# A change to a kernel

A Trainium2 kernel in raw Bass. Each change is traced through the code before it is run; then its result is given, and at the end why.

## The inputs

From the reference program:

~~~python
kernel_name = 'mk_metaformer_d1_conv_nchw2048_r4_c02cf1'
_drawn_inputs = setup_inputs
def setup_inputs(seed: int=0):
    np.random.seed(seed)
    _w = jnp.asarray
    def _rec_inputs():
        import jax
        import jax.numpy as jnp
        _gk = jax.random.key(seed)
        x = -0.0002221 + 1 * jax.random.normal(jax.random.fold_in(_gk, 1), (16, 512, 24, 8), jnp.float32)
        return x
    x = _rec_inputs()
    def _L0_conv_setup():
        import jax, jax.numpy as jnp
        from jax import lax
        import numpy as np
        B, C, H, W = (16, 512, 24, 8)
        CR = C // 8
        key = jax.random.key(seed)
        k1, k2, k3, k4 = jax.random.split(key, 4)
        x = jax.random.normal(k1, (B, C, H, W), dtype=jnp.float32)
        fc1_w = jax.random.normal(k2, (CR, C), dtype=jnp.float32) * (1.0 / np.sqrt(C))
        fc2_w = jax.random.normal(k3, (C, CR), dtype=jnp.float32) * (1.0 / np.sqrt(CR))
        sa_w = jax.random.normal(k4, (1, 2, 7, 7), dtype=jnp.float32) * 0.1
        return {'x': x, 'fc1_w': fc1_w, 'fc2_w': fc2_w, 'sa_w': sa_w}
    _L0_conv_all = _L0_conv_setup()
    _L0_conv_in = {k: v for k, v in _L0_conv_all.items() if k in ('fc1_w', 'fc2_w', 'sa_w')}
    del _L0_conv_all
    def _L0_ffn_setup():
        import jax, jax.numpy as jnp
        import numpy as np
        EPS = 1e-05
        def _bitlinear(x, w):
            rms = jax.lax.rsqrt(jnp.maximum(jnp.mean(w * w), EPS))
            w_quant = jnp.clip(jnp.round(w * rms), -1.0, 1.0) / rms
            w_quant = jax.lax.stop_gradient(w_quant - w) + w
            scale = 127.0 / jnp.maximum(jnp.max(jnp.abs(x), axis=-1, keepdims=True), EPS)
            x_quant = jnp.clip(jnp.round(x * scale), -128.0, 127.0) / scale
            x_quant = jax.lax.stop_gradient(x_quant - x) + x
            return jnp.einsum('bsd,fd->bsf', x_quant, w_quant)
        key = jax.random.key(seed)
        k1, k2, k3 = jax.random.split(key, 3)
        n_embd, d_ff = (512, 2048)
        B, S = (4, 512)
        x = jax.random.normal(k1, (B, S, n_embd), dtype=jnp.float32)
        w1 = jax.random.normal(k2, (d_ff, n_embd), dtype=jnp.float32) * 0.02
        w2 = jax.random.normal(k3, (n_embd, d_ff), dtype=jnp.float32) * 0.02
        return {'x': x, 'w1': w1, 'w2': w2}
    _L0_ffn_all = _L0_ffn_setup()
    _L0_ffn_in = {k: v for k, v in _L0_ffn_all.items() if k in ('w1', 'w2')}
    del _L0_ffn_all
    return {'x': x, 'L0_conv_fc1_w': _L0_conv_in['fc1_w'], 'L0_conv_fc2_w': _L0_conv_in['fc2_w'], 'L0_conv_sa_w': _L0_conv_in['sa_w'], 'L0_ffn_w1': _L0_ffn_in['w1'], 'L0_ffn_w2': _L0_ffn_in['w2']}
def setup_inputs(seed=0):
    import zlib
    import numpy as np
    out = dict(_drawn_inputs(seed))
    spreads = {}
    factors = {}
    for name, (base, spread) in spreads.items():
        noise = np.random.default_rng([zlib.crc32(name.encode()), seed]).standard_normal(out[name].shape)
        drawn = base * np.exp(spread * noise) if base else spread * noise
        out[name] = jnp.asarray(drawn.astype(out[name].dtype))
    for name, factor in factors.items():
        out[name] = (out[name] * factor).astype(out[name].dtype)
    return out
~~~

## The kernel

This version passes the check below. Parts that the changes do not touch are left out, as marked.

~~~python
import concourse.bass as bass
from concourse import mybir
from contextlib import ExitStack
def metaformer_kernel(nc, x, fc1_w, fc2_w, sa_w, w1, w2, out):
    f32, f16, bf16 = mybir.dt.float32, mybir.dt.float16, mybir.dt.bfloat16
    ALU, ACT, AX = mybir.AluOpType, mybir.ActivationFunctionType, mybir.AxisListType
    B, C, H, W = x.shape
    F = w1.shape[0]
    J = fc1_w.shape[0]
    KS = sa_w.shape[2]
    HALO = KS // 2
    P = 128
    IMG = H * W
    TOK = 2 * IMG
    NT = TOK // P
    NC = C // P
    NF = F // P
    FB = F // 512
    NP = B // 2
    ROWS = P // W
    SPLIT = IMG - P
    EPS = 1e-5
    LN_EPS1, LN_EPS2 = 1e-6, 1e-5
    F16_ZERO = 1536.0
    MAGIC = 1.5 * 2 ** 23 + 0x6600
    x_v = x.rearrange("b (k p) h w -> b p k (h w)", p=P)
    out_v = out.rearrange("b (k p) h w -> b p k (h w)", p=P)
    ctx = ExitStack()
    with ctx:
        def sb(name, shape, dt=f32):
            return ctx.enter_context(nc.sbuf_tensor(name, shape, dt))
        def pb(name, shape, dt=f32):
            return ctx.enter_context(nc.psum_tensor(name, shape, dt))
        def sem(name):
            return ctx.enter_context(nc.semaphore(name))
        w1_room = sb("w1_room", [P, NF * C])
        w1_raw = w1_room[:, :].rearrange("p (k c) -> p k c", c=C)
        w2_raw = sb("w2_raw", [P, NC, F])
        w1T = sb("w1T", [P, NC, F], f16)
        w2T = sb("w2T", [P, NF, C], f16)
        fc1_raw = sb("fc1_raw", [J, C])
        fc2_raw = sb("fc2_raw", [P, NC, J])
        fc1T = sb("fc1T", [P, NC, J])
        fc2T = sb("fc2T", [J, C])
        w_sq = sb("w_sq", [P, 2, 4])
        w_sum = sb("w_sum", [P, 2])
        w_ms = sb("w_ms", [P, 2])
        w_rms = sb("w_rms", [P, 2])
        w_unit = sb("w_unit", [P, 2])
        inv_n = sb("inv_n", [P, P])
        half_pow = sb("half_pow", [P, NT])
        id32 = sb("id32", [P, P])
        id16 = sb("id16", [P, P], f16)
        idb = sb("idb", [P, P], bf16)
        TAPS = KS * W
        DIAG0 = P
        diagonal = sb("diagonal", [TAPS, DIAG0 + TAPS + P], bf16)
        taps_rev = sb("taps_rev", [TAPS, 2, W])
        taps = sb("taps", [TAPS, 2, W])
        taps_r1 = sb("taps_r1", [TAPS, 2, W])
        taps_split = sb("taps_split", [TAPS, 3, 2, W], bf16)
        band = sb("band", [P, 3, 2, 3 * ROWS, W], bf16)
        band_mid = sb("band_mid", [P, 3, 2, ROWS, W], bf16)
        img_pick = sb("img_pick", [6, TOK], bf16)
        x_in = [sb(f"x_in{i}", [P, NC, TOK]) for i in range(2)]
        xt = [sb(f"xt{i}", [P, NT, C]) for i in range(2)]
        v1 = sb("v1", [P, NT, C])
        pv = [sb(f"pv{i}", [P, NT, C]) for i in range(2)]
        t = [sb(f"t{i}", [P, NT, C]) for i in range(2)]
        cen = [sb(f"cen{i}", [P, C]) for i in range(2)]
        xq = [sb(f"xq{i}", [P, NT, NC, P], f16) for i in range(2)]
        GSTEP = F + 8
        g = [w1_room[:, i * GSTEP:i * GSTEP + F] for i in range(2)]
        g_eps = [w1_room[:, i * GSTEP + F:i * GSTEP + F + 1] for i in range(2)]
        g16 = [w2_raw[:, 0, i * F // 2:(i + 1) * F // 2].bitcast(f16) for i in range(2)]
        hq = [sb(f"hq{i}", [P, NF, P], f16) for i in range(2)]
        res = [sb(f"res{i}", [P, C]) for i in range(2)]
        out_sb = [w1_room[:, 2 * GSTEP + i * NC * TOK:2 * GSTEP + (i + 1) * NC * TOK].rearrange("p (k t) -> p k t", k=NC)
                  for i in range(2)]
        junk = sb("junk", [P, F], bf16)
        junk_v = sb("junk_v", [P, F], bf16)
        junk_p = sb("junk_p", [P, C], bf16)
        junk_m = sb("junk_m", [P, 2, IMG], bf16)
        sharp_bias = sb("sharp_bias", [P, 1])
        st1 = sb("st1", [P, NT, 6])
        mv1 = sb("mv1", [P, NT, 2])
        minus_mean = sb("minus_mean", [P, NT])
        ve1 = sb("ve1", [P, NT])
        rs1 = sb("rs1", [P, NT])
        pooled = sb("pooled", [P, NC, 4])
        conv_sum = sb("conv_sum", [P, NT])
        hid_r = sb("hid_r", [J, 4])
        hid = sb("hid", [J, 2])
        ca_tanh = sb("ca_tanh", [P, NC, 2])
        ca = sb("ca", [P, NC, 2, 3])
        caT = sb("caT", [6, C], bf16)
        ch_stat = [sb(f"ch_stat{i}", [P, NT, 2, 3]) for i in range(2)]
        sg_tanh = [sb(f"sg_tanh{i}", [P, NT]) for i in range(2)]
        sg = [sb(f"sg{i}", [P, NT]) for i in range(2)]
        st2 = sb("st2", [P, 6])
        mv2 = [sb(f"mv2_{i}", [P, 2]) for i in range(2)]
        ve2 = sb("ve2", [P, 1])
        rs2 = [sb(f"rs2_{i}", [P, 1]) for i in range(2)]
        amax1 = sb("amax1", [P, 1])
        lim1 = sb("lim1", [P, 1])
        rec1 = sb("rec1", [P, 1])
        q1 = [sb(f"q1_{i}", [P, 1]) for i in range(2)]
        s1 = [sb(f"s1_{i}", [P, NT]) for i in range(2)]
        amax2 = sb("amax2", [P, 2])
        lim127 = sb("lim127", [P, 1])
        q2 = [sb(f"q2_{i}", [P, 1]) for i in range(2)]
        s2 = [sb(f"s2_{i}", [P, 1]) for i in range(3)]
        ps_h = [pb(f"ps_h{i}", [P, 512]) for i in range(2)]
        ps_t = [pb(f"ps_t{i}", [P, 1024], f16) for i in range(2)]
        ps_o = pb("ps_o", [P, 512])
        front = [pb(f"front{i}", [P, 512]) for i in range(2)]
        small = pb("small", [P, 512])
        front16 = [b[:, :].bitcast(f16) for b in front]
        h_start = [ps_h[0][:, :], ps_h[1][:, :], ps_h[0][:, :], ps_h[1][:, :]]
        h_loop = [ps_h[0][:, :], ps_h[1][:, :], ps_t[0][:, :].bitcast(f32), ps_t[1][:, :].bitcast(f32)]
        fc1_ps = small[0:J, 16:20]
        fc2_ps = small[:, 32:32 + 2 * NC].rearrange("p (k i) -> p k i", i=2)
        conv_ps = small[:, 48:48 + 3 * NT].rearrange("p (o j) -> p o j", j=3)
        ms_ps = ps_o[:, 4 * P - 2:4 * P]
        ROW_COLS = 3 * 2 * W
        BAND_ROWS = ROWS + 2 * HALO
        PER_BANK = 512 // ROW_COLS
        band_ps = [(0, PER_BANK, ps_h[0][:, 0:PER_BANK * ROW_COLS]),
                   (PER_BANK, PER_BANK, ps_h[1][:, 0:PER_BANK * ROW_COLS]),
                   (2 * PER_BANK, BAND_ROWS - 2 * PER_BANK,
                    small[:, 256:256 + (BAND_ROWS - 2 * PER_BANK) * ROW_COLS])]
        caT_ps = small[:, 128:128 + C // 2].bitcast(bf16)
        x_loaded = [sem(f"x_loaded{i}") for i in range(2)]
        w1_loaded = [sem(f"w1_loaded{i}") for i in range(4)]
        w2_loaded = [sem(f"w2_loaded{i}") for i in range(4)]
        fc_loaded = sem("fc_loaded")
        taps_loaded = sem("taps_loaded")
        out_stored = [sem(f"out_stored{i}") for i in range(2)]
        consts_ready = sem("consts_ready")
        masks_ready = sem("masks_ready")
        taps_zeroed = sem("taps_zeroed")
        band_zeroed = sem("band_zeroed")
        fc_turned = sem("fc_turned")
        fc_ready = sem("fc_ready")
        taps_turned = sem("taps_turned")
        taps_ready = sem("taps_ready")
        w_clipped = sem("w_clipped")
        band_placed = sem("band_placed")
        band_ready = sem("band_ready")
        squares_done = sem("squares_done")
        w_sum_ready = sem("w_sum_ready")
        ms_ready = sem("ms_ready")
        w_ms_ready = sem("w_ms_ready")
        w_rms_ready = sem("w_rms_ready")
        w_even_rounded = sem("w_even_rounded")
        w_odd_rounded = sem("w_odd_rounded")
        w_turned = sem("w_turned")
        w_copied_s = sem("w_copied_s")
        w_copied_v = sem("w_copied_v")
        w_unit_ready = sem("w_unit_ready")
        vector_step = sem("vector_step")
        pool_step = sem("pool_step")
# ... lines 163 to 171 left out
        fc1_done = sem("fc1_done")
        hid_ready = sem("hid_ready")
        fc2_done = sem("fc2_done")
        ca_tanh_ready = sem("ca_tanh_ready")
        ca_ready = sem("ca_ready")
        ca_turned = sem("ca_turned")
        caT_ready = sem("caT_ready")
        ca_spread = sem("ca_spread")
        scaled = sem("scaled")
# ... lines 181 to 204 left out
            def __init__(self, c):
                self.c, self.par = c, c % 2
            def at(self, k, more=0):
                return k * self.c + more
            def half(self, k, more=0):
                return k * (self.c // 2) + more
            def plus(self, d):
                return Pair(self.c + d)
        class Tile:
            def __init__(self, pair, s):
                self.pair, self.s = pair.plus(s // NT), s % NT
                self.par = (self.pair.par * NT + self.s) % 2
                self.third = self.s % 3
            def at(self, k=1, more=0):
                return self.pair.at(NT * k, self.s * k + more)
            def turns(self, more=0):
                return 16 * (self.at() // 2 + 1 + more)
        SQUARES_BY_VECTOR = [(2,), (2, 3)]
        BY_VECTOR = [(1, 3), (1, 5)]
        BY_SCALAR = [[n for n in range(8) if n not in BY_VECTOR[k]] for k in range(2)]
        def copied(k, n):
            for semaphore, banks in ((w_copied_v, BY_VECTOR), (w_copied_s, BY_SCALAR)):
                if n in banks[k]:
                    return semaphore, k * len(banks[0]) + banks[k].index(n) + 1
        def wait(eng, semaphore, value):
            if value > 0:
                eng.wait_ge(semaphore, value)
        def weight_block(k, n, m):
            return (m // 2, 2 * n + m % 2) if k == 0 else (n // 2, n % 2 * 8 + m)
        def weight_dst(k, n):
            if k == 0:
                return w1T[:, :, 2 * n * P:(2 * n + 2) * P]
            return w2T[:, n % 2 * 8:(n % 2 + 1) * 8, tile_cols(n // 2)]
        def weight_src(k, n):
            return ps_t[n % 2][:, :].rearrange("p (a b) -> p a b", b=2 * P if k == 0 else P)
        def quarter(k, raw, i):
            return raw[:, 4 * i:4 * i + 4, :] if k == 0 else raw[:, i, :]
        OUT_BANK, V1_BANK, XQ_BANK, X_BANK, CA_BANK = [0, 1, 0], [1, 0, 0, 0], [1, 1, 0], [0, 1, 1], [0, 1, 1]
        def wait_all(eng, pairs):
            for semaphore, value in pairs:
                wait(eng, semaphore, value)
        def low_halves(ap):
            return ap.bitcast(f16).rearrange("p (c two) -> p c two", two=2)[:, :, 0]
        def high_words(ap):
            return ap.bitcast(bf16).rearrange("p (n j two) -> p n j two", j=3, two=2)[:, :, :, 1]
        def tile_cols(s):
            return slice(s * P, (s + 1) * P)
        @block.sync
        def _(sp):
            def load_x(pair):
                wait(sp, x_turned, pair.at(NT, -NT))
                for i in range(2):
                    sp.dma_start(x_in[pair.par][:, :, i * IMG:(i + 1) * IMG],
                                 x_v[pair.at(2, i)]).then_inc(x_loaded[pair.par], 16)
            def store_out(pair):
                for i in range(2):
                    wait(sp, out_ready, pair.at(NT, 2 + i))
                    sp.dma_start(out_v[pair.at(2, i)], out_sb[pair.par][:, :, i * IMG:(i + 1) * IMG]).then_inc(out_stored[pair.par], 16)
            for par in range(2):
                sp.sem_inc(out_stored[par], 32)
# ... lines 265 to 279 left out
            def turn_h(tile):
                wait(sp, o_done, tile.at(1, -1))
                for half in range(2):
                    wait(sp, g16_ready, tile.at(2, half + 1))
                    sp.dma_start_transpose(hq[tile.par][:, half * NF // 2:(half + 1) * NF // 2, :],
                                           g16[tile.par][:, half * F // 2:(half + 1) * F // 2]
                                           ).then_inc(h_turned[tile.par][half], 16)
# ... lines 287 to 292 left out
                    load_x(Pair(c + 3))
                turn_h(Tile(Pair(c), 2))
                if c < NP - 1:
                    turn_h(Tile(Pair(c + 1), 0))
            store_out(Pair(NP - 1))
            for par in range(2):
                sp.wait_ge(out_stored[par], 32 * NP // 2 + 32)
        @block.gpsimd
        def _(pool):
            made = [0]
            def step(ins):
                made[0] += 1
                ins.then_inc(pool_step, 1)
            pool.memset(taps_rev[:, :, :], 0.0).then_inc(taps_zeroed, 1)
            for m in (id32, id16, idb):
                step(pool.memset(m[:, :], 0.0))
            step(pool.memset(diagonal[:, :], 0.0))
            step(pool.memset(img_pick[:, :], 1.0))
            step(pool.memset(half_pow[:, :], -0.5))
            pool.wait_ge(pool_step, made[0])
            for m in (id32, id16, idb):
                pool.affine_select(out=m[:, :], in_=m[:, :], compare_op=ALU.not_equal, fill=1.0, base=0,
                                   pattern=[[-1, P]], channel_multiplier=1).then_inc(consts_ready, 1)
            pool.affine_select(out=diagonal[:, :], in_=diagonal[:, :], compare_op=ALU.not_equal, fill=1.0,
                               base=-DIAG0, pattern=[[1, DIAG0 + TAPS + P]],
                               channel_multiplier=-1).then_inc(consts_ready, 1)
            pool.affine_select(out=img_pick[:, 0:IMG], in_=img_pick[:, 0:IMG], compare_op=ALU.is_ge, fill=0.0,
                               base=2, pattern=[[0, IMG]], channel_multiplier=-1).then_inc(consts_ready, 1)
            pool.affine_select(out=img_pick[:, IMG:TOK], in_=img_pick[:, IMG:TOK], compare_op=ALU.is_ge, fill=0.0,
                               base=-3, pattern=[[0, IMG]], channel_multiplier=1).then_inc(consts_ready, 1)
            pool.memset(band[:, :, :, :, :], 0.0).then_inc(band_zeroed, 1)
            pool.memset(band_mid[:, :, :, :, :], 0.0).then_inc(band_zeroed, 1)
            def weight_rms(k):
                pool.wait_ge(w_ms_ready, k + 1)
                pool.tensor_tensor(w_rms[:, k:k + 1], w_ms[:, k:k + 1], half_pow[:, 0:1], ALU.pow).then_inc(w_rms_ready, 1)
            def round_weights(k, raw):
                pool.wait_ge(w_rms_ready, k + 1)
                for i in (1, 3):
                    part = quarter(k, raw, i)
                    pool.tensor_scalar(part, part, w_rms[:, k:k + 1], MAGIC, ALU.mult, ALU.add).then_inc(w_odd_rounded, 1)
            class Chain:
                def __init__(self, done):
                    self.done = done
                def mark(self, ins):
                    self.done += 1
                    ins.then_inc(pool_step, 1)
                def link(self, ins):
                    self.mark(ins)
                    pool.wait_ge(pool_step, self.done)
            chain = Chain(made[0])
            def rstd(out_ap, tmp, var, eps, n, signal):
                chain.link(pool.tensor_scalar(tmp, var, eps, 1.0, ALU.add, ALU.mult))
                pool.tensor_tensor(out_ap, tmp, half_pow[:, 0:n], ALU.pow).then_inc(signal, 1)
            def normalise1(pair, *tiles):
                cols = slice(tiles[0], tiles[-1] + 1)
                wait(pool, stats1_ready, pair.at(NT, tiles[-1] + 1))
                chain.link(pool.tensor_scalar(ve1[:, cols], mv1[:, cols, 1], LN_EPS1, 1.0, ALU.add, ALU.mult))
                chain.mark(pool.tensor_tensor(rs1[:, cols], ve1[:, cols], half_pow[:, cols], ALU.pow))
                chain.link(pool.tensor_scalar(minus_mean[:, cols], mv1[:, cols, 0], -1.0, 0.0, ALU.mult, ALU.add))
                wait(pool, v1_turned, pair.at(NC))
                wait(pool, scaled, pair.at(NT))
                for s in tiles:
                    pool.tensor_scalar(v1[:, s, :], xt[pair.par][:, s, :], minus_mean[:, s:s + 1], rs1[:, s:s + 1],
                                       ALU.add, ALU.mult).then_inc(normed, 1)
            def rstd2(tile):
                wait(pool, stats2_ready, tile.at(1, 1))
                wait(pool, q1_ready, tile.at(1, -1))
                rstd(rs2[tile.par][:, :], ve2[:, :], mv2[tile.par][:, 1:2], LN_EPS2, 1, rs2_ready)
            def round_x(tile):
                wait(pool, q1_ready, tile.at(1, 1))
                c = cen[tile.par]
                pool.tensor_scalar(c[:, :], c[:, :], q1[tile.par][:, 0:1], MAGIC, ALU.mult, ALU.add).then_inc(cen_rounded, 1)
                if tile.at() == 0:
                    pool.wait_ge(w_unit_ready, 1)
                wait(pool, g_ready, tile.at(FB, FB - NT * FB))
                pool.tensor_scalar(s1[tile.pair.par][:, tile.s:tile.s + 1], lim1[:, :], w_unit[:, 0:1], 1.0,
                                   ALU.mult, ALU.mult).then_inc(s1_ready, 1)
            def round_g(tile):
                wait(pool, q2_ready, tile.at(1, 1))
                for half in range(2):
                    part = g[tile.par][:, half * F // 2:(half + 1) * F // 2]
                    pool.tensor_scalar(part, part, q2[tile.par][:, 0:1], MAGIC, ALU.mult, ALU.add).then_inc(g_rounded, 1)
                if tile.at() == 0:
                    pool.wait_ge(w_unit_ready, 2)
                wait(pool, res_ready, tile.at(1, -2))
                pool.tensor_scalar(s2[tile.third][:, :], lim127[:, :], w_unit[:, 1:2], 1.0,
                                   ALU.mult, ALU.mult).then_inc(s2_ready, 1)
# ... lines 380 to 394 left out
            def body(pair, attend, normalise, turn):
                for s in range(NT):
                    if normalise:
                        rstd2(Tile(pair.plus(1), s))
                        round_x(Tile(pair.plus(1), s))
                    if turn and s == NT - 1:
                        normalise1(pair.plus(3), 0, 1)
                    if normalise or s < NT - 2:
                        round_g(Tile(pair, s + 2))
                if turn:
                    normalise1(pair.plus(3), 2)
# ... lines 406 to 408 left out
        def _(act):
            for i in range(2):
                act.dma_start(x_in[0][:, :, i * IMG:(i + 1) * IMG], x_v[i]).then_inc(x_loaded[0], 16)
            act.dma_start(fc1_raw[:, :], fc1_w).then_inc(fc_loaded, 16)
            act.dma_start(fc2_raw[:, :, :], fc2_w.rearrange("(k p) j -> p k j", p=P)).then_inc(fc_loaded, 16)
            def copy(out_ap, in_ap, signal, func=ACT.Copy, **more):
                act.activation(out_ap, in_ap, func, **more).then_inc(signal, 1)
            def copy_x(tile, bank):
                wait(act, x_turned, tile.at(1, 1))
                wait(act, q1_ready, tile.at(1, 1 - 2 * NT))
                copy(xt[tile.pair.par][:, tile.s, :], front[bank][:, :], xt_ready)
            def token_mean(pair, k, bank):
                wait(act, max_ready, pair.at(NC, k + 1))
                if k == 0:
                    wait(act, fc1_done, pair.at(1))
                for i in range(2):
                    wait(act, mean_ready, pair.at(2 * NC, 2 * k + i - 1))
                    copy(junk_m[:, i, :], front[bank][:, i * IMG:(i + 1) * IMG], mean_ready, scale=1.0 / IMG,
                         accum_out=pooled[:, k, 2 + i:3 + i])
            def gate_channels(pair):
                wait(act, fc2_done, pair.at(1, 1))
                wait(act, ca_ready, pair.at(1))
                copy(ca_tanh[:, :, :], fc2_ps, ca_tanh_ready, ACT.Tanh, scale=0.5)
            def copy_caT(pair):
                wait(act, ca_turned, pair.at(1, 1))
                wait(act, ca_spread, pair.at(NT))
                copy(caT[:, :], caT_ps[0:6, :], caT_ready)
            def sum_channels(tile):
                wait(act, scaled, tile.at(1, 1))
                wait(act, stat_ready, tile.pair.at(1, -1))
                wait(act, summed, tile.at())
                copy(junk_p[:, :], pv[tile.pair.par][:, tile.s, :], summed, scale=1.0 / C,
                     accum_out=ch_stat[tile.pair.par][:, tile.s, 0, 0:1])
            def gate_tokens(pair):
                wait(act, conv_sum_ready, pair.at(1, 1))
                copy(sg_tanh[pair.par][:, :], conv_sum[:, :], sg_tanh_ready, ACT.Tanh, scale=0.5)
            def copy_xq(tile, bank):
                wait(act, xq_turned, tile.at(1, 1))
                wait(act, h_done, tile.at(FB, FB - NT * FB))
                copy(xq[tile.pair.par][:, tile.s, :, :],
                     front16[bank][:, 0:C].rearrange("p (k q) -> p k q", k=NC), xq_ready, bias=-F16_ZERO)
            def gelu(tile, gate=None, banks=h_loop, blocks=range(FB)):
                wait(act, s1_ready, tile.at(1, 1))
                for b in blocks:
                    if b == 0 and gate:
                        gate_tokens(gate)
                    wait(act, h_done, tile.at(FB, b + 1))
                    copy(g[tile.par][:, b * 512:(b + 1) * 512], banks[b], g_ready, ACT.Gelu,
                         scale=s1[tile.pair.par][:, tile.s:tile.s + 1])
            def pack_g(tile, out_tile=None, out_bank=None, halves=range(2)):
                if tile.at() < 2:
                    act.wait_ge(w_turned, 10)
                for half in halves:
                    cols = slice(half * F // 2, (half + 1) * F // 2)
                    wait(act, g_rounded, tile.at(2, half + 1))
                    wait(act, h_turned[tile.par][half], tile.turns(-1))
                    copy(g16[tile.par][:, cols], low_halves(g[tile.par][:, cols]), g16_ready, bias=-F16_ZERO)
                    if half == 0 and out_tile:
                        copy_out(out_tile, out_bank)
            def copy_out(tile, bank):
                wait(act, res_turned, tile.at(1, 1))
                wait(act, out_stored[tile.pair.par], tile.pair.half(32, 32))
                copy(out_sb[tile.pair.par][:, :, tile_cols(tile.s)],
                     front[bank][:, :].rearrange("p (k q) -> p k q", k=NC), out_ready)
            def squares(k, raw, loaded, turns):
                for turn in turns:
                    i = [i for i in range(4) if i not in SQUARES_BY_VECTOR[k]][turn]
                    act.wait_ge(loaded[i], 16)
                    wait(act, squares_done, 3 * k + turn)
                    dst = junk[:, :].rearrange("p (a b) -> p a b", b=C) if k == 0 else junk[:, :]
                    copy(dst, quarter(k, raw, i), squares_done, ACT.Square, accum_out=w_sq[:, k, i:i + 1])
            def copy_weights(k, banks):
                for n in banks:
                    act.wait_ge(w_turned, 8 * k + n + 1)
                    copy(weight_dst(k, n), weight_src(k, n), w_copied_s, ACT.Tanh, scale=16.0,
                         bias=sharp_bias[:, 0:1])
            pair0, pair1, pair2 = Pair(0), Pair(1), Pair(2)
            for s in range(NT):
                copy_x(Tile(pair0, s), s % 2)
            act.wait_ge(fc_turned, 1)
            copy(fc1T[:, :, :], ps_o[:, 0:NC * J].rearrange("p (k j) -> p k j", k=NC), fc_ready)
            act.wait_ge(fc_turned, 2)
            copy(fc2T[:, :], front[1][0:J, :], fc_ready)
            for k in range(NC):
                token_mean(pair0, k, k % 2)
            squares(0, w1_raw, w1_loaded, (0, 1))
            gate_channels(pair0)
            squares(0, w1_raw, w1_loaded, (2,))
            copy_caT(pair0)
            for s in range(NT):
                sum_channels(Tile(pair0, s))
            for s in range(NT):
                copy_x(Tile(pair1, s), (s + 1) % 2)
            act.wait_ge(masks_ready, 2)
            copy_weights(0, (0, 2))
            gate_tokens(pair0)
            copy_weights(0, (4, 5, 6, 7))
            squares(1, w2_raw, w2_loaded, (0,))
            copy_xq(Tile(pair0, 0), 0)
            token_mean(pair1, 0, 1)
            squares(1, w2_raw, w2_loaded, (1,))
            gelu(Tile(pair0, 0), None, h_start, (0, 1))
            token_mean(pair1, 1, 1)
# ... lines 512 to 579 left out
        def _(dve):
            class Chain:
                def __init__(self):
                    self.done = 0
                def link(self, ins):
                    self.done += 1
                    ins.then_inc(vector_step, 1)
                    self.wait()
                def mark(self, ins):
                    self.done += 1
                    ins.then_inc(vector_step, 1)
                def wait(self):
                    dve.wait_ge(vector_step, self.done)
            chain = Chain()
            link = chain.link
            def stats1(pair, *tiles):
                channel_stats(pair, *tiles)
                aggregate(pair, *tiles)
            def channel_stats(pair, *tiles):
                for s in tiles:
                    wait(dve, xt_ready, pair.at(NT, s + 1))
                    chain.mark(dve.bn_stats(st1[:, s, :], xt[pair.par][:, s, :]))
            def aggregate(pair, *tiles):
                chain.wait()
                wait(dve, normed, pair.at(NT))
                for s in tiles:
                    dve.bn_aggr(mv1[:, s, :], st1[:, s, :]).then_inc(stats1_ready, 1)
            def token_max(pair, k, bank):
                wait(dve, v1_turned, pair.at(NC, k + 1))
                if k == 0:
                    wait(dve, fc1_done, pair.at(1))
                dve.tensor_reduce(pooled[:, k, 0:2], front[bank][:, 0:TOK].rearrange("p (i t) -> p i t", i=2),
                                  AX.X, ALU.max).then_inc(max_ready, 1)
            def hidden(pair):
                wait(dve, fc1_done, pair.at(1, 1))
                wait(dve, fc2_done, pair.at(1))
                link(dve.tensor_scalar(hid_r[:, :], fc1_ps, 0.0, None, ALU.max))
                dve.tensor_tensor(hid[:, :], hid_r[:, 0:2], hid_r[:, 2:4], ALU.add).then_inc(hid_ready, 1)
            def split_gate(pair):
                wait(dve, ca_tanh_ready, pair.at(1, 1))
                wait(dve, ca_turned, pair.at(1))
                parts = ca[:, :, :, :].rearrange("p k i j -> p (k i) j")
                heads = high_words(ca[:, :, :, :].rearrange("p k i j -> p (k i j)"))
                link(dve.tensor_scalar(parts[:, :, 0], ca_tanh[:, :, :].rearrange("p k i -> p (k i)"), 0.5, 0.5,
                                       ALU.mult, ALU.add))
                link(dve.tensor_tensor(parts[:, :, 1], parts[:, :, 0], heads[:, :, 0], ALU.subtract))
                dve.tensor_tensor(parts[:, :, 2], parts[:, :, 1], heads[:, :, 1], ALU.subtract).then_inc(ca_ready, 1)
            def scale_channels(tile, bank):
                wait(dve, ca_spread, tile.at(1, 1))
                wait(dve, normed, tile.at(1, 1))
                dve.tensor_tensor_reduce(out=pv[tile.pair.par][:, tile.s, :], in0=v1[:, tile.s, :],
                                         in1=front[bank][:, :], scale=1.0, scalar=-3.0e38, op0=ALU.mult,
                                         op1=ALU.max, accum_out=ch_stat[tile.pair.par][:, tile.s, 1, 0:1]
                                         ).then_inc(scaled, 1)
            def split_stats(pair):
                wait(dve, summed, pair.at(NT, NT))
                wait(dve, scaled, pair.at(NT, NT))
                wait(dve, conv_done, pair.at(1))
                flat = ch_stat[pair.par][:, :, :, :]
                parts = flat.rearrange("p s c j -> p (s c) j")
                heads = high_words(flat.rearrange("p s c j -> p (s c j)"))
                link(dve.tensor_tensor(parts[:, :, 1], parts[:, :, 0], heads[:, :, 0], ALU.subtract))
                dve.tensor_tensor(parts[:, :, 2], parts[:, :, 1], heads[:, :, 1], ALU.subtract).then_inc(stat_ready, 1)
            def sum_conv(pair):
                wait(dve, conv_done, pair.at(1, 1))
                wait(dve, sg_tanh_ready, pair.at(1))
                dve.tensor_reduce(conv_sum[:, :], conv_ps, AX.X, ALU.add).then_inc(conv_sum_ready, 1)
            def token_gate(pair):
                wait(dve, sg_tanh_ready, pair.at(1, 1))
                link(dve.tensor_scalar(sg[pair.par][:, :], sg_tanh[pair.par][:, :], 0.5, 0.5, ALU.mult, ALU.add))
            def add_attention(tile):
                par, s = tile.pair.par, tile.s
                t_tile = t[par][:, s, :]
                wait(dve, scaled, tile.at(1, 1))
                wait(dve, xt_ready, tile.at(1, 1))
                wait(dve, res_ready, tile.at(1, 1 - 2 * NT))
                link(dve.scalar_tensor_tensor(t_tile, pv[par][:, s, :], sg[par][:, s:s + 1],
                                              xt[par][:, s, :], ALU.mult, ALU.add))
                link(dve.bn_stats(st2[:, :], t_tile))
                wait(dve, rs2_ready, tile.at(1, -1))
                dve.bn_aggr(mv2[tile.par][:, :], st2[:, :]).then_inc(stats2_ready, 1)
# ... lines 661 to 673 left out
            def hidden_max(tile, i):
                wait(dve, g_ready, tile.at(FB, (i + 1) * FB // 2))
                if tile.at() < 2:
                    dve.wait_ge(eps_ready, 2)
                first = tile.par * GSTEP
                chain.mark(dve.tensor_reduce(amax2[:, i:i + 1],
                                             w1_room[:, first + i * F // 2:first + (i + 1) * F // 2 + i], AX.X,
                                             ALU.max, apply_absolute_value=True))
            def hidden_scale(tile):
                chain.wait()
                wait(dve, s2_ready, tile.at())
                link(dve.tensor_scalar(lim127[:, :], amax2[:, 0:1], amax2[:, 1:2], 1.0 / 127.0, ALU.max, ALU.mult))
                wait(dve, g_rounded, tile.at(2, -2))
                dve.reciprocal(q2[tile.par][:, :], lim127[:, :]).then_inc(q2_ready, 1)
            def add_ffn(tile):
                wait(dve, o_done, tile.at(1, 1))
                wait(dve, s2_ready, tile.at(1, 1))
                dve.scalar_tensor_tensor(res[tile.par][:, :], ps_o[:, :], s2[tile.third][:, 0:1],
                                         t[tile.pair.par][:, tile.s, :], ALU.mult, ALU.add).then_inc(res_ready, 1)
            def squares(k, raw, loaded):
                for i in SQUARES_BY_VECTOR[k]:
                    dve.wait_ge(loaded[i], 16)
                    part = quarter(k, raw, i)
                    dst = junk_v[:, :].rearrange("p (a b) -> p a b", b=C) if k == 0 else junk_v[:, :]
                    link(dve.tensor_tensor_reduce(out=dst, in0=part, in1=part, scale=1.0, scalar=0.0, op0=ALU.mult,
                                                  op1=ALU.add, accum_out=w_sq[:, k, i:i + 1]))
            def weight_sum(k):
                dve.wait_ge(squares_done, 3 + 2 * k)
                dve.tensor_reduce(w_sum[:, k:k + 1], w_sq[:, k, :], AX.X, ALU.add).then_inc(w_sum_ready, 1)
            def weight_floor(k):
                dve.wait_ge(ms_ready, k + 1)
                dve.tensor_scalar(w_ms[:, k:k + 1], ms_ps[:, k:k + 1], EPS, None, ALU.max).then_inc(w_ms_ready, 1)
            def round_weights(k, raw):
                dve.wait_ge(w_rms_ready, k + 1)
                for i in (0, 2):
                    part = quarter(k, raw, i)
                    dve.tensor_scalar(part, part, w_rms[:, k:k + 1], MAGIC, ALU.mult, ALU.add).then_inc(w_even_rounded, 1)
                if k == 1:
                    dve.reciprocal(w_unit[:, k:k + 1], w_rms[:, k:k + 1]).then_inc(w_unit_ready, 1)
                    return
                link(dve.reciprocal(w_unit[:, k:k + 1], w_rms[:, k:k + 1]))
                dve.tensor_scalar(w_unit[:, k:k + 1], w_unit[:, k:k + 1], 1.0 / 127.0, None,
                                  ALU.mult).then_inc(w_unit_ready, 1)
            def copy_weights(k, banks):
                for n in banks:
                    dve.wait_ge(w_turned, 8 * k + n + 1)
                    dst = weight_dst(k, n)
                    dve.tensor_scalar(dst, weight_src(k, n), F16_ZERO - 1, F16_ZERO + 1, ALU.max,
                                      ALU.min).then_inc(w_clipped, 1)
                    dve.wait_ge(w_clipped, copied(k, n)[1])
                    dve.tensor_scalar(dst, dst, -F16_ZERO, None, ALU.add).then_inc(w_copied_v, 1)
            def make_taps():
                dve.wait_ge(taps_loaded, 16 * W)
                for w in range(W):
                    dve.tensor_copy(taps[:, :, w], taps_rev[:, :, W - 1 - w]).then_inc(taps_turned, 1)
                dve.wait_ge(taps_turned, W)
                link(dve.tensor_copy(taps_split[:, 0], taps[:, :, :]))
                link(dve.tensor_tensor(taps_r1[:, :, :], taps[:, :, :], taps_split[:, 0], ALU.subtract))
                link(dve.tensor_copy(taps_split[:, 1], taps_r1[:, :, :]))
                dve.tensor_tensor(taps_split[:, 2], taps_r1[:, :, :], taps_split[:, 1],
                                  ALU.subtract).then_inc(taps_ready, 1)
            def make_bands():
                dve.wait_ge(band_zeroed, 2)
                dve.wait_ge(band_placed, 1)
                band_v = band[:, :, :, :, :].rearrange("p j c r w -> p (j c) r w")
                mid_v = band_mid[:, :, :, :, :].rearrange("p j c r w -> p (j c) r w")
                for row, n, src in band_ps:
                    first = ROWS - HALO + row
                    link(dve.tensor_copy(band_v[:, :, first:first + n, :],
                                         src.rearrange("p (r jc w) -> p jc r w", r=n, w=W)))
                for lo, hi, parts in ((0, H - ROWS, slice(0, SPLIT)), (H - ROWS, ROWS, slice(SPLIT, P))):
                    dve.tensor_copy(mid_v[parts, :, lo:hi, :],
                                    band_v[parts, :, ROWS + lo:ROWS + hi, :]).then_inc(band_ready, 1)
            dve.memset(inv_n[:, :], 1.0 / (F * C)).then_inc(masks_ready, 1)
            dve.memset(sharp_bias[:, :], -16.0 * F16_ZERO).then_inc(masks_ready, 1)
# ... lines 749 to 865 left out
        def _(pe):
            def turn_x(tile, bank, freed):
                wait(pe, x_loaded[tile.pair.par], tile.pair.half(32, 32))
                wait_all(pe, freed)
                for k in range(NC):
                    last = pe.transpose(front[bank][:, tile_cols(k)], x_in[tile.pair.par][:, k, tile_cols(tile.s)],
                                        id32[:, :])
                last.then_inc(x_turned, 1)
                return [(xt_ready, tile.at(1, 1))]
            def turn_v1(pair, k, bank, freed):
                wait(pe, normed, pair.at(NT, NT))
                wait_all(pe, freed)
                for s in range(NT):
                    last = pe.transpose(front[bank][:, tile_cols(s)], v1[:, s, tile_cols(k)], id32[:, :])
                last.then_inc(v1_turned, 1)
                return [(mean_ready, pair.at(2 * NC, 2 * k + 2))]
            def fc1(pair):
                wait(pe, max_ready, pair.at(NC, NC))
                wait(pe, mean_ready, pair.at(2 * NC, 2 * NC))
                wait(pe, conv_sum_ready, pair.at(1))
                for k in range(NC):
                    last = pe.matmul(fc1_ps, fc1T[:, k, :], pooled[:, k, :], start=(k == 0), stop=(k == NC - 1))
                last.then_inc(fc1_done, 1)
            def fc2(pair):
                wait(pe, hid_ready, pair.at(1, 1))
                for k in range(NC):
                    last = pe.matmul(fc2_ps[:, k, :], fc2T[:, tile_cols(k)], hid[:, :], start=True, stop=True)
                last.then_inc(fc2_done, 1)
            def turn_ca(pair):
                wait(pe, ca_ready, pair.at(1, 1))
                heads = high_words(ca[:, :, :, :].rearrange("p k i j -> p (k i j)"))
                for k in range(NC):
                    last = pe.transpose(caT_ps[0:6, tile_cols(k)],
                                        heads[:, 2 * k:2 * k + 2, :].rearrange("p i j -> p (i j)"), idb[:, :])
                last.then_inc(ca_turned, 1)
            def spread_ca(tile, bank, freed):
                wait(pe, caT_ready, tile.pair.at(1, 1))
                wait_all(pe, freed)
                pe.matmul(front[bank][:, :], img_pick[:, tile_cols(tile.s)], caT[:, :], start=True,
                          stop=True).then_inc(ca_spread, 1)
                return [(scaled, tile.at(1, 1))]
            def conv(pair):
                wait(pe, stat_ready, pair.at(1, 1))
                heads = high_words(ch_stat[pair.par][:, :, :, :].rearrange("p s c j -> p (s c j)"))
                for o in range(NT):
                    near = [i for i in range(NT) if abs(i - o) <= 1]
                    terms = [(i, ch, j) for i in near for ch in range(2) for j in range(3)]
                    for n, (i, ch, j) in enumerate(terms):
                        rows = ROWS * (o - i + 1)
                        mat = band_mid[:, j, ch] if i == o == 1 else band[:, j, ch, rows:rows + ROWS]
                        last = pe.matmul(conv_ps[:, o, :], mat.rearrange("p r w -> p (r w)"), heads[:, 2 * i + ch, :],
                                         start=(n == 0), stop=(n == len(terms) - 1))
                last.then_inc(conv_done, 1)
            def turn_xq(tile, bank, freed):
                wait(pe, cen_rounded, tile.at(1, 1))
                wait_all(pe, freed)
                q = low_halves(cen[tile.par][:, :])
                for k in range(NC):
                    last = pe.transpose(front16[bank][:, tile_cols(k)], q[:, tile_cols(k)], id16[:, :])
                last.then_inc(xq_turned, 1)
                return [(xq_ready, tile.at(1, 1))]
            def ffn_in(tile, banks=h_loop, blocks=range(FB)):
                wait(pe, xq_ready, tile.at(1, 1))
                if banks is h_start:
                    before = [-1, 0, 1, 2]
                else:
                    before = [-1, 0, 0, 0] if tile.at() == 2 else [-3, -2, -1, 0]
                for b in blocks:
                    wait(pe, g_ready, tile.at(FB, before[b]))
                    for k in range(NC):
                        last = pe.matmul(banks[b], xq[tile.pair.par][:, tile.s, k, :],
                                         w1T[:, k, b * 512:(b + 1) * 512], start=(k == 0), stop=(k == NC - 1))
                    last.then_inc(h_done, 1)
            def ffn_out(tile, quarters):
                for i in quarters:
                    wait(pe, h_turned[tile.par][i // 2], tile.turns())
                    if i == 0:
                        wait(pe, res_ready, tile.at(1, 0))
                    for k in range(i * NF // 4, (i + 1) * NF // 4):
                        last = pe.matmul(ps_o[:, :], hq[tile.par][:, k, :], w2T[:, k, :],
                                         start=(k == 0), stop=(k == NF - 1))
                    if i == 3:
                        last.then_inc(o_done, 1)
            def turn_res(tile, bank, freed):
                wait(pe, res_ready, tile.at(1, 1))
                wait_all(pe, freed)
                for k in range(NC):
                    last = pe.transpose(front[bank][:, tile_cols(k)], res[tile.par][:, tile_cols(k)], id32[:, :])
                last.then_inc(res_turned, 1)
                return [(out_ready, tile.at(1, 1))]
            def weight_mean(k):
                pe.wait_ge(w_sum_ready, k + 1)
                pe.wait_ge(masks_ready, 1)
                pe.wait_ge(fc_ready, 2)
                wait(pe, w_ms_ready, k)
                pe.matmul(ms_ps[:, k:k + 1], inv_n[:, :], w_sum[:, k:k + 1], start=True, stop=True).then_inc(ms_ready, 1)
            def turn_weights(k, raw, banks):
                for n in banks:
                    i = n // 2
                    pe.wait_ge(w_odd_rounded if i % 2 else w_even_rounded, 2 * k + i // 2 + 1)
                    if n >= 2 or k:
                        pe.wait_ge(*copied(k, n - 2) if n >= 2 else copied(k - 1, n + 6))
                    for m in range(8):
                        c, f = weight_block(k, n, m)
                        src = raw[:, f, tile_cols(c)] if k == 0 else raw[:, c, tile_cols(f)]
                        last = pe.transpose(ps_t[n % 2][:, tile_cols(m)], low_halves(src), id16[:, :])
                    last.then_inc(w_turned, 1)
            def turn_fc():
                pe.wait_ge(fc_loaded, 32)
                for k in range(NC):
                    last = pe.transpose(ps_o[:, k * J:(k + 1) * J], fc1_raw[:, tile_cols(k)], id32[0:J, 0:J])
                last.then_inc(fc_turned, 1)
                pe.wait_ge(xt_ready, 2)
                for k in range(NC):
                    last = pe.transpose(front[1][0:J, tile_cols(k)], fc2_raw[:, k, :], id32[:, :])
                last.then_inc(fc_turned, 1)
                return [(fc_ready, 2)]
            def place_bands():
                pe.wait_ge(taps_ready, 1)
                for row, n, dst in band_ps:
                    for i in range(n):
                        start = DIAG0 - W * (row + i - 2 * HALO)
                        last = pe.matmul(dst[:, i * ROW_COLS:(i + 1) * ROW_COLS], diagonal[:, start:start + P],
                                         taps_split[:, :, :, :].rearrange("k j c w -> k (j c w)"), start=True, stop=True)
                last.then_inc(band_placed, 1)
            def weights_ready(k):
                pe.wait_ge(*copied(k, BY_VECTOR[k][-1]))
                pe.wait_ge(*copied(k, BY_SCALAR[k][-1]))
            pair0, pair1, pair2 = Pair(0), Pair(1), Pair(2)
            pe.wait_ge(consts_ready, 6)
            a = turn_x(Tile(pair0, 0), 0, [])
            b = turn_x(Tile(pair0, 1), 1, [])
# ... lines 998 to 1000 left out
            b = turn_v1(pair0, 0, 0, a)
            a, b = b, [(fc_ready, 2)]
            b = turn_v1(pair0, 1, 1, b)
            a = turn_v1(pair0, 2, 0, a)
# ... lines 1005 to 1113 left out
_INS = ["x", "L0_conv_fc1_w", "L0_conv_fc2_w", "L0_conv_sa_w", "L0_ffn_w1", "L0_ffn_w2"]
def kernel(**inputs):
# ... lines 1116 to 1121 left out
    for name in _INS:
        a = _np.ascontiguousarray(inputs[name])
        arrays[f"in_{name}"] = a
        args.append(nc.dram_tensor(f"in_{name}", a.shape, _mybir.dt.from_np(a.dtype), kind="ExternalInput").ap())
    shape = inputs["x"].shape
    args.append(nc.dram_tensor("out_0", shape, _mybir.dt.float32, kind="ExternalOutput").ap())
# ... lines 1128 to 1131 left out
~~~

## The check

Each version is built for the chip and then run in the instruction-level simulator with its race detector on. The run must end, and the outputs must be finite and agree with the reference within bounds. A version can fail by a data race, a semaphore race, a deadlock, NaN or inf, wrong values, a read of memory that it has not written, or a refusal by the build. The simulator fills memory that was never written with NaN and refuses most reads of bytes that still belong to an earlier tile.

## Change 1, to the kernel above

~~~diff
--- before.py
+++ after.py
@@ -41,7 +41,7 @@
         fc1_raw = sb("fc1_raw", [J, C])
         fc2_raw = sb("fc2_raw", [P, NC, J])
         fc1T = sb("fc1T", [P, NC, J])
-        fc2T = sb("fc2T", [J, C])
+        fc2T = sb("fc2T", [P, C])
         w_sq = sb("w_sq", [P, 2, 4])
         w_sum = sb("w_sum", [P, 2])
         w_ms = sb("w_ms", [P, 2])
@@ -61,7 +61,7 @@
         taps_split = sb("taps_split", [TAPS, 3, 2, W], bf16)
         band = sb("band", [P, 3, 2, 3 * ROWS, W], bf16)
         band_mid = sb("band_mid", [P, 3, 2, ROWS, W], bf16)
-        img_pick = sb("img_pick", [6, TOK], bf16)
+        img_pick = sb("img_pick", [P, TOK], bf16)
         x_in = [sb(f"x_in{i}", [P, NC, TOK]) for i in range(2)]
         xt = [sb(f"xt{i}", [P, NT, C]) for i in range(2)]
         v1 = sb("v1", [P, NT, C])
@@ -90,10 +90,11 @@
         pooled = sb("pooled", [P, NC, 4])
         conv_sum = sb("conv_sum", [P, NT])
         hid_r = sb("hid_r", [J, 4])
-        hid = sb("hid", [J, 2])
+        hid = sb("hid", [P, 2])
         ca_tanh = sb("ca_tanh", [P, NC, 2])
-        ca = sb("ca", [P, NC, 2, 3])
-        caT = sb("caT", [6, C], bf16)
+        ca_row = sb("ca_row", [P, 6 * NC + P])
+        ca = ca_row[:, 0:6 * NC].rearrange("p (k i j) -> p k i j", k=NC, i=2)
+        caT = sb("caT", [P, C], bf16)
         ch_stat = [sb(f"ch_stat{i}", [P, NT, 2, 3]) for i in range(2)]
         sg_tanh = [sb(f"sg_tanh{i}", [P, NT]) for i in range(2)]
         sg = [sb(f"sg{i}", [P, NT]) for i in range(2)]
@@ -137,6 +138,7 @@
         taps_loaded = sem("taps_loaded")
         out_stored = [sem(f"out_stored{i}") for i in range(2)]
         consts_ready = sem("consts_ready")
+        rest_zeroed = sem("rest_zeroed")
         masks_ready = sem("masks_ready")
         taps_zeroed = sem("taps_zeroed")
         band_zeroed = sem("band_zeroed")
@@ -310,6 +312,7 @@
             step(pool.memset(img_pick[:, :], 1.0))
             step(pool.memset(half_pow[:, :], -0.5))
             pool.wait_ge(pool_step, made[0])
+            pool.memset(fc2T[:, :], 0.0).then_inc(rest_zeroed, 1)
             for m in (id32, id16, idb):
                 pool.affine_select(out=m[:, :], in_=m[:, :], compare_op=ALU.not_equal, fill=1.0, base=0,
                                    pattern=[[-1, P]], channel_multiplier=1).then_inc(consts_ready, 1)
@@ -320,6 +323,12 @@
                                base=2, pattern=[[0, IMG]], channel_multiplier=-1).then_inc(consts_ready, 1)
             pool.affine_select(out=img_pick[:, IMG:TOK], in_=img_pick[:, IMG:TOK], compare_op=ALU.is_ge, fill=0.0,
                                base=-3, pattern=[[0, IMG]], channel_multiplier=1).then_inc(consts_ready, 1)
+            pool.wait_ge(consts_ready, 6)
+            pool.affine_select(out=img_pick[:, IMG:TOK], in_=img_pick[:, IMG:TOK], compare_op=ALU.is_ge, fill=0.0,
+                               base=5, pattern=[[0, IMG]], channel_multiplier=-1).then_inc(consts_ready, 1)
+            pool.memset(hid[:, :], 0.0).then_inc(rest_zeroed, 1)
+            pool.memset(ca_row[:, :], 0.0).then_inc(rest_zeroed, 1)
+            pool.memset(caT[:, :], 0.0).then_inc(rest_zeroed, 1)
             pool.memset(band[:, :, :, :, :], 0.0).then_inc(band_zeroed, 1)
             pool.memset(band_mid[:, :, :, :, :], 0.0).then_inc(band_zeroed, 1)
             def weight_rms(k):
@@ -432,7 +441,9 @@
             def copy_caT(pair):
                 wait(act, ca_turned, pair.at(1, 1))
                 wait(act, ca_spread, pair.at(NT))
-                copy(caT[:, :], caT_ps[0:6, :], caT_ready)
+                if pair.c == 0:
+                    act.wait_ge(rest_zeroed, 4)
+                copy(caT[0:6, :], caT_ps[0:6, :], caT_ready)
             def sum_channels(tile):
                 wait(act, scaled, tile.at(1, 1))
                 wait(act, stat_ready, tile.pair.at(1, -1))
@@ -488,7 +499,8 @@
             act.wait_ge(fc_turned, 1)
             copy(fc1T[:, :, :], ps_o[:, 0:NC * J].rearrange("p (k j) -> p k j", k=NC), fc_ready)
             act.wait_ge(fc_turned, 2)
-            copy(fc2T[:, :], front[1][0:J, :], fc_ready)
+            act.wait_ge(rest_zeroed, 1)
+            copy(fc2T[0:J, :], front[1][0:J, :], fc_ready)
             for k in range(NC):
                 token_mean(pair0, k, k % 2)
             squares(0, w1_raw, w1_loaded, (0, 1))
@@ -614,12 +626,16 @@
                 wait(dve, fc1_done, pair.at(1, 1))
                 wait(dve, fc2_done, pair.at(1))
                 link(dve.tensor_scalar(hid_r[:, :], fc1_ps, 0.0, None, ALU.max))
-                dve.tensor_tensor(hid[:, :], hid_r[:, 0:2], hid_r[:, 2:4], ALU.add).then_inc(hid_ready, 1)
+                if pair.c == 0:
+                    dve.wait_ge(rest_zeroed, 2)
+                dve.tensor_tensor(hid[0:J, :], hid_r[:, 0:2], hid_r[:, 2:4], ALU.add).then_inc(hid_ready, 1)
             def split_gate(pair):
                 wait(dve, ca_tanh_ready, pair.at(1, 1))
                 wait(dve, ca_turned, pair.at(1))
-                parts = ca[:, :, :, :].rearrange("p k i j -> p (k i) j")
-                heads = high_words(ca[:, :, :, :].rearrange("p k i j -> p (k i j)"))
+                if pair.c == 0:
+                    dve.wait_ge(rest_zeroed, 3)
+                parts = ca.rearrange("p k i j -> p (k i) j")
+                heads = high_words(ca.rearrange("p k i j -> p (k i j)"))
                 link(dve.tensor_scalar(parts[:, :, 0], ca_tanh[:, :, :].rearrange("p k i -> p (k i)"), 0.5, 0.5,
                                        ALU.mult, ALU.add))
                 link(dve.tensor_tensor(parts[:, :, 1], parts[:, :, 0], heads[:, :, 0], ALU.subtract))
@@ -893,13 +909,14 @@
                 last.then_inc(fc2_done, 1)
             def turn_ca(pair):
                 wait(pe, ca_ready, pair.at(1, 1))
-                heads = high_words(ca[:, :, :, :].rearrange("p k i j -> p (k i j)"))
+                heads = ca_row[:, :].bitcast(bf16).rearrange("p (n two) -> p n two", two=2)[:, :, 1]
                 for k in range(NC):
-                    last = pe.transpose(caT_ps[0:6, tile_cols(k)],
-                                        heads[:, 2 * k:2 * k + 2, :].rearrange("p i j -> p (i j)"), idb[:, :])
+                    last = pe.transpose(caT_ps[:, tile_cols(k)], heads[:, 6 * k:6 * k + P], idb[:, :])
                 last.then_inc(ca_turned, 1)
             def spread_ca(tile, bank, freed):
                 wait(pe, caT_ready, tile.pair.at(1, 1))
+                if tile.at() == 0:
+                    pe.wait_ge(consts_ready, 7)
                 wait_all(pe, freed)
                 pe.matmul(front[bank][:, :], img_pick[:, tile_cols(tile.s)], caT[:, :], start=True,
                           stop=True).then_inc(ca_spread, 1)
~~~

### Trace

1. Hunks in order.
   - `fc2T`, `img_pick`, `hid` and `caT` grow to P rows. `ca` becomes a view of the new `ca_row` [P, 152].
   - New semaphore `rest_zeroed`.
   - Pool: a memset of `fc2T`, a wait on `consts_ready` 6, a second `affine_select` on `img_pick[:, IMG:TOK]` (`consts_ready` 7), and memsets of `hid`, `ca_row` and `caT` (`rest_zeroed` 2, 3, 4).
   - ScalarE: `copy_caT` waits for 4 and writes `caT[0:6]`; the `fc2T` copy waits for 1 and writes `fc2T[0:J]`.
   - VectorE: `hidden` waits for 2 and writes `hid[0:J]`; `split_gate` waits for 3 and views `ca` differently.
   - TensorE: `turn_ca` transposes 128 columns into all of `caT_ps`; `spread_ca` waits for `consts_ready` 7 at tile 0.

2. Shapes: C=512, J=64, NC=4, IMG=192, TOK=384, NT=3, P=128. `fc2` contracts `fc2T[:, tile_cols(k)]` [128,128] with `hid[:, :]` [128,2], so both have 128 partitions. Rows 64..127 contribute 0·0 once both memsets land, and rows 0..63 give the old sum. Likewise `spread_ca` contracts 128 rows of `img_pick` and `caT`.

3. Who writes rows 64..127 of `fc2T` before PE reads them? `pool.memset(fc2T[:, :], 0.0).then_inc(rest_zeroed, 1)` is the first increment of that semaphore. ScalarE waits for 1 before `copy(fc2T[0:J, :], ...)`, so the copy cannot be overwritten by the memset. PE reaches `fc2` after `hid_ready` 1, which VectorE raises after `dve.wait_ge(rest_zeroed, 2)`, which implies the first memset too. For the copied rows, `fc_ready` 2 is in the freed list `a, b = b, [(fc_ready, 2)]` handed to `turn_v1(pair0, 1, 1, b)`, earlier in the PE stream. Ordered on both halves.

4. `hid`: memset is increment 2, VectorE waits for 2 on pair 0, then writes rows 0..63. Later pairs write only rows 0..63, and rows 64..127 stay zero. The existing wait `fc2_done, pair.at(1)` still guards the overwrite.

5. Can increments of `rest_zeroed` arrive out of order, so that a wait for 2 or 3 is met by another memset? All four come from the one Pool queue, which the Trainium skill calls strict FIFO at engine level; the skill warns that separate Q7 cores may run ahead into the next instruction, but an instruction's completion needs all eight cores, and a core finishes its share of one memset before starting its share of the next. So a completed later memset means the earlier ones landed too.

6. `img_pick` values. Memset gives 1 on all 128 rows. Columns 0..191: `base=2`, multiplier -1 keeps 2-p≥0, rows 0..2. Columns 192..383: p-3≥0 keeps rows 3..127. The added select has 5-p≥0, leaving rows 3..5. Rows 6..127 are therefore zero in both halves. The in-place reread on Pool comes after `pool.wait_ge(consts_ready, 6)`; the six earlier increments are three identities, `diagonal` and two `img_pick` selects, so both earlier selects have landed. Pool waits only on its own issued work, so no cycle arises.

7. Does the seventh increment disturb PE's early `pe.wait_ge(consts_ready, 6)`? The seventh is issued only after six have arrived, so value 6 always means the first six. PE reads `img_pick` only in `spread_ca`, and tile 0 waits for 7; tiles 1, 2 and later follow in PE order if tile 0 is first, as the per-tile `ca_spread` counts require. Closed.

8. `caT`: ScalarE waits for `rest_zeroed` 4 before writing rows 0..5; PE waits for `caT_ready`. Rows 6..127 are zero from the memset. `caT_ps[0:6, :]` is still the only part read.

9. The view `ca`: `ca_row[:, 0:24]` split as k=4, i=2, j=3, word 6k+3i+j. Merging `(k i)` has strides 6 and 3, mergeable; `(k i j)` is 24 contiguous words, which `bitcast(bf16)` turns into 48. `heads` in `turn_ca` is 304 halves, odd ones taken, so column n is the high half of word n. For k=0 columns 0..127 are read, for k=3 columns 18..145, under 152. Row r<6 of block k is column 6k+r, the same (i, j) order as before. Columns 24..151 are zero from the memset; VectorE waited for 3 before the first `ca` write, and `ca_ready` passes that order to PE.

10. Does reading later blocks' columns race? All of `ca` is written before `ca_ready`, and the next `split_gate` waits for `ca_turned`, raised by the last transpose; TensorE matmuls complete in program order. Ordered.

11. The wider PSUM write. `caT_ps` is `small` columns 128..383, now on 128 partitions instead of 6. `fc1_ps` (16..19), `fc2_ps` (32..39) and `conv_ps` (48..56) are disjoint. The third `band_ps` part is columns 256..351: BAND_ROWS=22, PER_BANK=10, two rows of 48. It overlaps on all partitions, but it already overlapped on rows 0..5 with the same instructions as the other party. Any order that covers those rows covers rows 6..127, since it is a semaphore or queue order between whole instructions. The centre of the call order is left out.

12. Bank conflicts: the write now touches quadrants 1..3 of `small`. Printed readers there (`hidden`, `gate_channels`, `copy_caT`, `sum_conv`, `make_bands`) all start at partition 0, so each already shared quadrant 0 with `turn_ca`; no new pair appears. The Trainium skill says a 2-byte transpose clears the bank's written bits, now in four quadrants. Is a group open then? `fc1` and `conv` each issue their whole accumulation inside one call on the in-order PE, and `fc2` is single-shot. None is split by `turn_ca`.

13. Legality: transpose bf16 in, bf16 out, `idb` [128,128], 128 columns, unit-step output starting on 4 bytes. Memsets and selects are Pool on SBUF. Space grows only by 512 B, since short tensors already reserve all partitions; the sum is near 198 KiB of about 208.

14. Weighing: no fault was found in the printed lines. The riskiest new access is PE's full-height read of `ca_row`, `hid`, `fc2T` and `caT`; it is closed by the `rest_zeroed` waits 1 to 4 and the ready semaphores behind them. The remaining doubt is the unseen call order around `small`. The forecast is a pass.

Verdict before the run: it passes the check (chance of passing: 91 in 100).

### Result

The version passed the check. It also gave the right result on a Trainium2 chip.

## Why change 1 passed

A near version failed with a data race:

~~~text
RaceCondition: Serialization hazard (Pool instruction with Q7 core 0 writing SBUF partitions 64-79 then Pool instruction with Q7 core 4 writing SBUF partitions 64-79): the earlier instruction is Pool instruction #12 and engine Pool is only synchronized with Pool instructions through #11 when the current instruction issues; two Q7 cores both reading, or both writing, the same 16 SBUF partitions at the same time can corrupt data and hang the Pool engine (seen on trn2 hardware). Make the Pool engine wait for the earlier instruction's completion before it issues the current one.
Earlier instruction:
[cut]
~~~

From that version to this one:

~~~diff
--- before.py
+++ after.py
@@ -313,5 +313,5 @@
             step(pool.memset(half_pow[:, :], -0.5))
             pool.wait_ge(pool_step, made[0])
-            pool.memset(fc2T[J:P, :], 0.0).then_inc(rest_zeroed, 1)
+            pool.memset(fc2T[:, :], 0.0).then_inc(rest_zeroed, 1)
             for m in (id32, id16, idb):
                 pool.affine_select(out=m[:, :], in_=m[:, :], compare_op=ALU.not_equal, fill=1.0, base=0,
@@ -327,5 +327,5 @@
             pool.affine_select(out=img_pick[:, IMG:TOK], in_=img_pick[:, IMG:TOK], compare_op=ALU.is_ge, fill=0.0,
                                base=5, pattern=[[0, IMG]], channel_multiplier=-1).then_inc(consts_ready, 1)
-            pool.memset(hid[J:P, :], 0.0).then_inc(rest_zeroed, 1)
+            pool.memset(hid[:, :], 0.0).then_inc(rest_zeroed, 1)
             pool.memset(ca_row[:, :], 0.0).then_inc(rest_zeroed, 1)
             pool.memset(caT[:, :], 0.0).then_inc(rest_zeroed, 1)
@@ -500,4 +500,5 @@
             copy(fc1T[:, :, :], ps_o[:, 0:NC * J].rearrange("p (k j) -> p k j", k=NC), fc_ready)
             act.wait_ge(fc_turned, 2)
+            act.wait_ge(rest_zeroed, 1)
             copy(fc2T[0:J, :], front[1][0:J, :], fc_ready)
             for k in range(NC):
@@ -626,4 +627,6 @@
                 wait(dve, fc2_done, pair.at(1))
                 link(dve.tensor_scalar(hid_r[:, :], fc1_ps, 0.0, None, ALU.max))
+                if pair.c == 0:
+                    dve.wait_ge(rest_zeroed, 2)
                 dve.tensor_tensor(hid[0:J, :], hid_r[:, 0:2], hid_r[:, 2:4], ALU.add).then_inc(hid_ready, 1)
             def split_gate(pair):
@@ -902,6 +905,4 @@
             def fc2(pair):
                 wait(pe, hid_ready, pair.at(1, 1))
-                if pair.c == 0:
-                    pe.wait_ge(rest_zeroed, 2)
                 for k in range(NC):
                     last = pe.matmul(fc2_ps[:, k, :], fc2T[:, tile_cols(k)], hid[:, :], start=True, stop=True)
~~~

The easiest place to break was the start partition of the new Pool memsets. The message gives the rule: two Q7 cores both writing, or both reading, the same 16 partitions need a completion wait between their Pool instructions. Cores are counted from an operand's start partition.

In the near version `pool.memset(fc2T[J:P, :], 0.0)` starts at partition 64, so core 0 writes 64-79. The `affine_select` calls behind it start at 0, so core 4 writes 64-79, with no wait between. The message names instruction #12, synchronized through #11. That is likely the `fc2T` memset, which directly follows `pool.wait_ge(pool_step, made[0])`, against the first select, `id32`. `hid[J:P, :]` sits the same way between the unwaited seventh select and the `ca_row` memset; no message names it.

Here `pool.memset(fc2T[:, :], 0.0)` and `pool.memset(hid[:, :], 0.0)` start at 0, so each 16-partition block keeps one core throughout the new Pool code. The full height then covers rows that other engines write. `act.wait_ge(rest_zeroed, 1)` before the `fc2T[0:J, :]` copy and `dve.wait_ge(rest_zeroed, 2)` before the `hid[0:J, :]` write keep zeros from landing over data.

The trace in hindsight. The forecast was right, but the cause that the near version exposes was only half covered. Steps 3 to 5 decided it: they close the zero-then-write order on `fc2T` and `hid`. Step 5 raised Q7 cores running ahead, yet asked only about semaphore order, not which core serves which partitions; its words on completion order hold whatever the start partition, while the hazard in the message is absent because every new memset starts at partition 0.

Step 13's "near 198 KiB" recounts from the printed shapes to 203912 bytes, about 199 KiB, still under 208.

Step 11 rested on the left-out call order around `small`. The result settles that doubt for the simulator, and the chip run gave the right values.

To carry over. When a change adds Pool instructions that zero part of a tensor, compare each operand's start partition with its unwaited Pool neighbours; and when such a memset covers rows that another engine writes, check that engine's wait on it.
